# A change to a kernel

A Trainium2 kernel in raw Bass. Each change is traced through the code before it is run; then its result is given, and at the end why.

## The inputs

The reference program's inputs, by name, type and shape:

~~~text
x: float32 [4, 128, 512]
ctx_512: float32 [4, 2048, 256]
L0_xattn_Wq: float32 [512, 512]
L0_xattn_bq: float32 [512]
L0_xattn_Wk: float32 [256, 512]
L0_xattn_bk: float32 [512]
L0_xattn_Wv: float32 [256, 512]
L0_xattn_bv: float32 [512]
L0_attn_D: float32 [512]
L0_attn_Lambda_re: float32 [64]
L0_attn_Lambda_im: float32 [64]
L0_attn_log_dt: float32 [512]
L0_attn_W_re: float32 [512, 64]
L0_attn_W_im: float32 [512, 64]
L0_ffn_w_gate: float32 [512, 8]
L0_ffn_b_gate: float32 [8]
L0_ffn_W1: float32 [8, 512, 2048]
L0_ffn_b1: float32 [8, 2048]
L0_ffn_W2: float32 [8, 2048, 512]
L0_ffn_b2: float32 [8, 512]
~~~

## The kernel

This version passes the check below. Parts that the changes do not touch are left out, as marked.

~~~python
from contextlib import ExitStack
import concourse.bass as bass
from concourse import mybir
F32 = mybir.dt.float32
I32 = mybir.dt.int32
U32 = mybir.dt.uint32
ALU = mybir.AluOpType
ACT = mybir.ActivationFunctionType
AX = mybir.AxisListType.X
P = 128
NB, LQ, D = 4, 128, 512
LK, DC = 2048, 256
NS = 64
NE, DM = 8, 2048
DCH, CCH, MCH = D // P, DC // P, DM // P
KCH = LK // P
# ... lines 17 to 22 stand in the diff
NB2 = 4
NSLOT = 10
UNITS = 4
EPS = 1e-5
ROUND = 1.5 * 2.0 ** 23
TWO_PI = 6.283185307179586
TABLES = {}
# ... lines 30 to 40 stand in the diff
FILLS = [(S_BANK[d], ("wqk", d)) for d in range(DCH)] + [(O_BANK, ("bias",))]
# ... lines 42 to 48 stand in the diff
def _value_fills(b):
    return [(T2, ("anT", b)), (T0, ("av", b))]
def _freq_fills(b):
    return [(T1, ("uc", b)), (T2, ("us", b))]
def _time_fills(b):
# ... lines 54 to 78 stand in the diff
for _bank, _what in FILLS:
# ... lines 80 to 86 stand in the diff
    with ExitStack() as stack:
        def sb(name, shape, dt=F32):
            return stack.enter_context(nc.sbuf_tensor(name, shape, dt))
        def sem(name):
            return stack.enter_context(nc.semaphore(name))
        bank = stack.enter_context(nc.psum_tensor("bank", [P, 8, 512], F32))
        ring = sb("ring", [P, NSLOT, 4096])
        x_sb = sb("x_sb", [P, NB, D])
# ... lines 95 to 98 left out
        wri = late[:, 2 * D:4 * D].rearrange("p (k h) -> p k h", k=2)
        dt_sb = late[:, 4 * D:5 * D]
# ... lines 101 to 105 left out
        def table(name):
            lo, hi = TABLES[name]
            return tab[:, lo:hi]
        ident, ones = table("ident"), table("ones")
        ctx_sb = [ring[:, b, :].rearrange("p (k c) -> p k c", k=KCH) for b in range(NB)]
        a_sin = ring[:, 2:4, :].rearrange("p s (a h) -> p (s a) h", h=D)
        a_tab = ring[:, 6:8, :].rearrange("p s (a h) -> p (s a) h", h=D)
        b_tab = ring[:, 4, :].rearrange("p (b h) -> p b h", h=D)
        b_sin1 = ring[:, 5, :].rearrange("p (b h) -> p b h", h=D)
        k_parts = ring[:, 5, :].rearrange("p (b h) -> p b h", h=D)
        b_sin2 = work[:].rearrange("p (b h) -> p b h", h=D)
# ... lines 117 to 124 left out
        ctx_t = scratch[:, 4096:6144].rearrange("p (u c n) -> p u c n", u=2, c=CCH)
# ... lines 126 to 128 left out
        bv_sb = kfreq[:, 0, :]
# ... lines 130 to 133 left out
        round_v = hbuf[:].rearrange("p (a h) -> p a h", h=D)
        wv_sb = hbuf[:].rearrange("p (c n) -> p c n", c=CCH)
        hid_t = hbuf[:].rearrange("p (y m s) -> p y m s", y=2, m=HB_CH)
        round_g = small[:].rearrange("p (a h) -> p a h", h=D)
        k_time = small[:, 0:D]
# ... lines 139 to 141 left out
        b2_sb = [work[:, i * D:(i + 1) * D] for i in range(NB2)]
        hid, x_win_2d, y_raw = [work[:, 2048 + i * D:2560 + i * D] for i in range(2)], work[:, 3072:3584], work[:, 3584:4096]
        x_win = x_win_2d.rearrange("p (c n) -> p c n", c=DCH)
        y_tok = xn2
        _next = [0]
        def col(n):
# ... lines 148 to 154 stand in the diff
        bkq_sb = col(2 * DCH).rearrange("p (e k) -> p e k", k=2)
        bkq_prod, bkq_sum = col(DCH), col(1)
        qbias, wqb, q_bk = col(3), col(DCH), col(NB)
        qmax, rsum, nbias = col(NB * NQ), col(NB * NQ), col(NB)
        rmax, rmax_q, rtot = col(1), col(1), col(1)
# ... lines 160 to 180 left out
        win_i = icols[:, 0:NE + 1]
        off_i = icols[:, 9:17]
# ... lines 183 to 186 left out
        filled = [sem(f"bank{k}_filled") for k in range(8)]
        drained = [sem(f"bank{k}_drained") for k in range(8)]
        place_loaded = [sem(f"place{k}_loaded") for k in range(NSLOT)]
        params_loaded, tab_loaded, x_loaded = sem("params_loaded"), sem("tab_loaded"), sem("x_loaded")
        qk_loaded, bv_loaded, wri_loaded = sem("qk_loaded"), sem("bv_loaded"), sem("wri_loaded")
        wv_loaded, gate_loaded, d_loaded = sem("wv_loaded"), sem("gate_loaded"), sem("d_loaded")
        bias_loaded = sem("bias_loaded")
        b2_loaded = [sem(f"b2_{i}_loaded") for i in range(NB2)]
        dve_step = sem("dve_step")
        pool_step = sem("pool_step")
# ... lines 197 to 203 stand in the diff
        u_ready, spec_ready, xn2_ready = sem("u_ready"), sem("spec_ready"), sem("xn2_ready")
        hot_ready, lsub_ready, lexp_ready = sem("hot_ready"), sem("lsub_ready"), sem("lexp_ready")
        windows_ready, rows_ready = sem("windows_ready"), sem("rows_ready")
        onehot_ready, pad_ready, xw_ready = sem("onehot_ready"), sem("pad_ready"), sem("xw_ready")
        h_filled = [sem(f"h{p}_filled") for p in range(2)]
        h_copied = [sem(f"h{p}_copied") for p in range(2)]
        t_filled = [sem(f"t{p}_filled") for p in range(2)]
        h_ready = [sem(f"h{p}_ready") for p in range(2)]
        o_done = [sem(f"o{p}_done") for p in range(2)]
        y_copied, y_added, rows_sent = sem("y_copied"), sem("y_added"), sem("rows_sent")
        gathered = [sem(f"gathered{b}") for b in range(NB)]
        result_ready, result_sent = sem("result_ready"), sem("result_sent")
# ... lines 216 to 219 left out
        def after_fill(eng, what):
            b, n = FILL_NO[what]
            eng.wait_ge(filled[b], n)
# ... lines 223 to 232 left out
        def may_read(eng, what):
            after_fill(eng, what)
            return bank[:, FILL_NO[what][0], :]
        def did_read(ins, what):
            ins.then_inc(drained[FILL_NO[what][0]], 1)
        def sorted_tokens(eng, c, copy):
            src = may_read(eng, ("xs", c))
            did_read(copy(xs_t[:, c, 0:NB * P], src), ("xs", c))
        def window_row(offset, i):
            return nc.s_assert_within(offset + i * P, 0, NB * P,
                                      skip_runtime_bounds_check_because="windows cover only the tokens there are")
        def hidden_may_copy(eng, parity, w, k):
            eng.wait_ge(h_filled[parity], 2 * w + k + 3)
            eng.wait_ge(t_filled[parity], 2 * w + k + 1)
# ... lines 247 to 261 stand in the diff
                if u < 2:
                    src = w1[e].rearrange("(d p) m -> p d m", p=P)[:, :, u * 1024:(u + 1) * 1024]
                    dst = place.rearrange("p (d m) -> p d m", d=DCH)
                else:
                    src = w2[e].rearrange("(m p) n -> p m n", p=P)[:, (u - 2) * 8:(u - 1) * 8, :]
                    dst = place.rearrange("p (m n) -> p m n", m=8)
                sp.dma_start(dst, src).then_inc(place_loaded[weight_place(j)], 16)
            for j in range(NSLOT):
                if j == 0:
                    after_fill(sp, ("k1", 7))
# ... lines 272 to 276 left out
            sp.wait_ge(windows_ready, 1)
            last = [sp.value_load(win_i[0:1, e + 1:e + 2], min_val=0, max_val=MAXW) for e in range(NE)]
            def load_b2(e):
                sp.dma_start(b2_sb[e % NB2], b2[e].partition_broadcast(P)).then_inc(b2_loaded[e % NB2], 16)
# ... lines 281 to 283 left out
            for j in range(NSLOT, NE * UNITS):
                e, u = divmod(j - NSLOT, UNITS)
                if u == 0 and 1 <= e <= NE - NB2:
                    sp.wait_ge(y_added, last[e - 1] + 1)
                    sp.wait_ge(b2_loaded[e - 1], 16)
                    load_b2(e - 1 + NB2)
                sp.wait_ge((h_filled if u < 2 else o_done)[1], 2 * last[e] + 1 + u % 2)
                sp.wait_ge(place_loaded[weight_place(j)], 16 * (weight_count(j) - 1))
                load_unit(j)
            for b in range(NB):
                sp.wait_ge(result_ready, b + 1)
# ... lines 295 to 313 stand in the diff
            act.wait_ge(step_mag_ready, 1)
            for i in range(AH + BL):
# ... lines 316 to 333 stand in the diff
                    if b > 0:
                        after_fill(act, ("pT", b - 1, j))
                    src = may_read(act, ("s", b, j))
                    did_read(act.activation(probs[:, j * 512:(j + 1) * 512], src, ACT.Exp,
                                            bias=nbias[:, b:b + 1], accum_out=rsum[:, NQ * b + j:NQ * b + j + 1]),
                             ("s", b, j))
            def turned_gate_rows(b):
                src = may_read(act, ("x2T", b))
# ... lines 342 to 347 stand in the diff
                    if j % 2:
                        src = may_read(act, ("pT", b, j))
                        if b > 0:
                            after_fill(act, ("pv", b - 1))
# ... lines 352 to 376 stand in the diff
                        for k in range(2):
                            hidden_may_copy(act, 0, w, k)
                            act.activation(hid[0], bank[:, H_BANK[0], :], ACT.Identity).then_inc(h_copied[0], 1)
# ... lines 380 to 388 left out
                        act.activation(y_raw, bank[:, Y_BANK, :], ACT.Identity).then_inc(y_copied, 1)
        @block.vector
        def _(dve):
            steps = [0]
            def link(ins):
                steps[0] += 1
# ... lines 395 to 405 stand in the diff
                for i, t in enumerate(tiles):
                    link(dve.bn_stats(bn6, x_sb[:, t, :]))
                    link(dve.bn_aggr(mv[:, 2 * i:2 * i + 2], bn6))
                var = mv.rearrange("p (t k) -> p t k", k=2)[:, 0:n, 1:2]
                dve.tensor_scalar(var_eps[:, 0:n].unsqueeze(2), var, EPS, None, ALU.add).then_inc(var_ready, 1)
                norms[0] += 1
                dve.wait_ge(rstd_ready, norms[0])
                for i, t in enumerate(tiles):
# ... lines 414 to 421 stand in the diff
            for d in range(DCH):
                src = may_read(dve, ("wqk", d))
                dve.tensor_copy(wqk[:, d, :], src[:, 0:DC])
                did_read(dve.tensor_copy(wqb[:, d:d + 1], src[:, DC:DC + 1]), ("wqk", d))
            src = may_read(dve, ("bias",))
            did_read(dve.tensor_copy(qbias, src[:, 0:3]), ("bias",))
            for b in range(NB):
# ... lines 429 to 450 stand in the diff
                    if j >= 2:
                        after_fill(dve, ("s", b, j - 2))
                    elif b > 0:
                        after_fill(dve, ("s", b - 1, j + 2))
                    did_read(dve.tensor_copy(ctx_t[:, j % 2, c, :], src), ("ct", b, j, c))
            def quarter_max(b, j):
                src = may_read(dve, ("s", b, j))
                return dve.tensor_reduce(qmax[:, NQ * b + j:NQ * b + j + 1], src, AX, ALU.max)
            def row_bias(b):
# ... lines 460 to 482 stand in the diff
                own = table("own").unsqueeze(1).unsqueeze(1).to_broadcast([P, 8, BL, HG])
                for g in range(8):
                    src = may_read(dve, ("k1", g)).rearrange("p (g b h) -> p g b h", g=8, b=BL)
                    if g == 0:
                        dve.wait_ge(b_tab_ready, 1)
# ... lines 488 to 494 stand in the diff
                for i in range(2):
                    src = may_read(dve, ("k3", i))
                    did_read(dve.tensor_copy(kfreq[:, i, :], src), ("k3", i))
            def attention_out(b):
                src = may_read(dve, ("pv", b))
# ... lines 500 to 510 stand in the diff
                if b == 0:
                    dve.wait_ge(wr_done, 1)
                layer_norm([b], [u_sb]).then_inc(u_ready, 1)
            def freq_reads(b):
                uc, us = may_read(dve, ("uc", b)), may_read(dve, ("us", b))
                kc, ks = kfreq[:, 0, :], kfreq[:, 1, :]
                dve.tensor_tensor(prod1, uc, ks, ALU.mult)
                did_read(dve.tensor_tensor(y_cos, uc, kc, ALU.mult), ("uc", b))
                dve.tensor_tensor(prod2, us, ks, ALU.mult)
                did_read(dve.tensor_tensor(y_sin, us, kc, ALU.mult), ("us", b))
                after_read(dve, ("us", b))
                dve.tensor_tensor(y_cos, y_cos, prod2, ALU.subtract)
                dve.tensor_tensor(y_sin, y_sin, prod1, ALU.add).then_inc(spec_ready, 1)
# ... lines 524 to 528 left out
            def gate_reads(b):
                dve.wait_ge(gate_loaded, 32)
                src = may_read(dve, ("lg", b))
                did_read(dve.tensor_tensor(logits[:, b, :], src[:, 0:NE], bg_sb[:], ALU.add), ("lg", b))
            for b in range(NB):
                for j in range(NQ):
                    if j % 2 == 0:
                        src = may_read(dve, ("pT", b, j))
                        if b > 0:
                            after_fill(dve, ("pv", b - 1))
# ... lines 539 to 563 stand in the diff
            time_reads(3)
            gate_reads(3)
            def per_e(v):
                return v.unsqueeze(2).to_broadcast([P, NB, NE])
            after_read(dve, ("lg", 3))
            link(dve.tensor_reduce(lmax, logits, AX, ALU.max))
            link(dve.tensor_tensor(first, logits, per_e(lmax), ALU.is_equal))
            link(dve.tensor_tensor(first, first, table("rank_e").unsqueeze(1).to_broadcast([P, NB, NE]), ALU.mult))
            link(dve.tensor_reduce(fmax, first, AX, ALU.max))
            dve.tensor_tensor(hot, first, per_e(fmax), ALU.is_equal).then_inc(hot_ready, 1)
            dve.tensor_tensor(lsub, logits, per_e(lmax), ALU.subtract).then_inc(lsub_ready, 1)
# ... lines 575 to 588 left out
            dve.tensor_tensor(onehot.rearrange("p b (k s) -> p b k s", k=NB),
                              table("iota").unsqueeze(1).unsqueeze(1).to_broadcast([P, NB, NB, P]),
                              slot_k.unsqueeze(3).to_broadcast([P, NB, NB, P]), ALU.is_equal).then_inc(onehot_ready, 1)
            link(dve.tensor_scalar(nwin, nwin, ROUND, None, ALU.add))
            link(dve.tensor_scalar(nwin, nwin, ROUND, None, ALU.subtract))
            link(dve.tensor_tensor(cum_prod, before, nwin.unsqueeze(1).to_broadcast([P, NE + 1, NE]), ALU.mult))
            link(dve.tensor_reduce(cum9, cum_prod, AX, ALU.add))
            dve.tensor_copy(win_i, cum9).then_inc(windows_ready, 1)
            dve.tensor_copy(off_i, off9[:, 0:NE]).then_inc(windows_ready, 1)
            dve.tensor_copy(row_i, slot).then_inc(rows_ready, 1)
            one_ahead = [*h_copied, *t_filled, *h_ready, y_copied, y_added]
            for i, s in enumerate(one_ahead + 2 * (h_filled + o_done)):
                dve.memset(spare[:, i:i + 1], 0.0).then_inc(s, 1)
            dve.wait_ge(lexp_ready, 1)
# ... lines 603 to 621 stand in the diff
                            dve.tensor_copy(hid[1], bank[:, H_BANK[1], :]).then_inc(h_copied[1], 1)
                            dve.wait_ge(t_filled[1], 2 * w + k + 2)
                            dve.wait_ge(o_done[1], 2 * w + k + 2)
                            for i in range(HB_CH):
                                m = HB_CH * (2 * k + 1) + i
                                ins = dve.tensor_scalar(hid_t[:, 1, i, :], bank[:, T_BANK[1], i * P:(i + 1) * P],
                                                        b1_sb[:, e, m:m + 1], 0.0, ALU.add, ALU.max)
                            ins.then_inc(h_ready[1], 1)
            for b in range(NB):
                dve.wait_ge(gathered[b], 16)
                dve.scalar_tensor_tensor(out=x_sb[:, b, :], in0=y_tok[:, b, :], scalar=prob[:, b:b + 1],
                                         in1=x_sb[:, b, :], op0=ALU.mult, op1=ALU.add).then_inc(result_ready, 1)
        @block.gpsimd
        def _(pool):
            steps = [0]
            def link(ins):
                steps[0] += 1
                ins.then_inc(pool_step, 1)
                pool.wait_ge(pool_step, steps[0])
# ... lines 641 to 662 stand in the diff
            pool.wait_ge(b_sin_ready, 2)
# ... lines 664 to 669 stand in the diff
            bounds = [pool.value_load(win_i[0:1, e:e + 1], min_val=0, max_val=MAXW) for e in range(NE + 1)]
            offsets = [pool.value_load(off_i[0:1, e:e + 1], min_val=0, max_val=NB * P) for e in range(NE)]
            for e in range(NE):
                pool.wait_ge(b2_loaded[e % NB2], 16 * (e // NB2 + 1))
                with pool.If(bounds[e] < bounds[e + 1]):
                    with pool.Fori(bounds[e], bounds[e + 1]) as w:
                        first_row = window_row(offsets[e], w - bounds[e])
                        pool.wait_ge(y_copied, w + 2)
                        pool.wait_ge(rows_sent, 16 * w + 16)
                        pool.tensor_tensor(y_out, y_raw, b2_sb[e % NB2], ALU.add).then_inc(y_added, 1)
                        pool.wait_ge(y_added, w + 2)
                        pool.dma_start(y_rows[bass.ds(first_row, P), :], y_out).then_inc(rows_sent, 16)
            pool.wait_ge(rows_sent, 16 * bounds[NE] + 16)
# ... lines 683 to 689 left out
        def _(pe):
            def col_slice(c):
                return slice(c * P, (c + 1) * P)
            pe.wait_ge(qk_loaded, 48)
# ... lines 694 to 706 left out
            pe.wait_ge(tab_loaded, 16)
            pe.wait_ge(bkq_ready, 1)
            did_fill(pe.matmul(dst[:, 2:3], ones, bkq_sum, start=True, stop=True), ("bias",))
            pe.wait_ge(xn1_ready, 1)
# ... lines 711 to 730 left out
            def turn_context(b, j):
                if j == 0:
                    pe.wait_ge(place_loaded[b], 16)
                for c in range(CCH):
                    dst = may_fill(pe, ("ct", b, j, c))
                    for k in range(KPQ):
                        ins = pe.transpose(dst[:, col_slice(k)], ctx_sb[b][:, KPQ * j + k, col_slice(c)], ident)
                    did_fill(ins, ("ct", b, j, c))
# ... lines 739 to 760 left out
            def kernel_products():
                pe.wait_ge(a_tab_ready, 1)
                pe.wait_ge(b_tab_ready, 1)
                a_cols = a_tab.rearrange("p a (h g) -> p (a h) g", h=HG)
                b_cols = b_tab.rearrange("p b (h g) -> p (b h) g", h=HG)
                for g in range(8):
                    dst = may_fill(pe, ("k1", g))
                    for i in range(8):
                        ins = pe.matmul(dst[:, i * BL * HG:(i + 1) * BL * HG], a_cols[:, :, 8 * g + i],
                                        b_cols[:, :, 8 * g + i], start=True, stop=True)
                    did_fill(ins, ("k1", g))
                dst = may_fill(pe, ("k2",))
                after_read(pe, ("k1", 6))
                after_read(pe, ("k1", 7))
                pick = table("pick")
                for i in range(BL):
                    ins = pe.matmul(dst, pick[:, BL - 1 - i:BL - 1 - i + P], k_parts[:, i, :],
                                    start=i == 0, stop=i == BL - 1)
                did_fill(ins, ("k2",))
                after_read(pe, ("k2",))
                for i in range(2):
                    dst = may_fill(pe, ("k3", i))
                    did_fill(pe.matmul(dst, table(("cos_f", "sin_f")[i]), k_time, start=True, stop=True), ("k3", i))
            def values(b):
# ... lines 785 to 790 left out
                pe.wait_ge(wv_loaded, 16)
# ... lines 792 to 800 left out
            def to_time(b):
# ... lines 802 to 804 left out
                did_fill(pe.matmul(dst, table("sin_t"), y_sin, start=False, stop=True), ("y", b))
            def gate(b):
                pe.wait_ge(xn2_ready, b + 1)
                dst = may_fill(pe, ("x2T", b))
                for c in range(DCH):
                    ins = pe.transpose(dst[:, col_slice(c)], xn2[:, b, col_slice(c)], ident)
                did_fill(ins, ("x2T", b))
                dst = may_fill(pe, ("lg", b))
                pe.wait_ge(gate_loaded, 32)
                after_read(pe, ("x2T", b))
# ... lines 815 to 841 stand in the diff
            to_time(3)
            gate(3)
            dst = may_fill(pe, ("route",))
            pe.wait_ge(hot_ready, 1)
            for b in range(NB):
                for s in range(b + 1):
                    pe.matmul(dst[:, b * NE:(b + 1) * NE], ones if s < b else table("earlier"), hot[:, s, :],
# ... lines 849 to 888 left out
            pe.wait_ge(windows_ready, 2)
            bounds = [pe.value_load(win_i[0:1, e:e + 1], min_val=0, max_val=MAXW) for e in range(NE + 1)]
# ... lines 891 to 907 left out
def shape_tables():
    import numpy as np
    t = np.zeros((P, TABLE_COLS), np.float32)
    def put(name, value):
        lo, hi = TABLES[name]
        t[:, lo:hi] = value
    p = np.arange(P)
    angle = np.pi * (((2 * p[None, :] + 1) * p[:, None]) % (4 * P)) / (2 * P)
    put("ident", np.eye(P))
    put("ones", 1.0)
    put("cos_f", np.cos(angle))
    put("sin_f", np.sin(angle))
    put("cos_t", np.cos(angle.T) / P)
    put("sin_t", np.sin(angle.T) / P)
    put("pick", np.arange(P + BL - 1)[None, :] == (BL * (p // HG) + BL - 1)[:, None])
    put("own", np.arange(HG)[None, :] == (p % HG)[:, None])
    put("earlier", p[:, None] < p[None, :])
    put("iota", np.arange(P))
# ... lines 926 to 934 stand in the diff
    from concourse.bass_utils import run_bass_kernel_spmd
    g = {k: np.asarray(v) for k, v in inputs.items()}
    nc = bacc.Bacc("TRN2", target_bir_lowering=False, num_devices=1)
    w_re_t, w_im_t = g["L0_attn_W_re"].T, g["L0_attn_W_im"].T
    lam = np.stack([g["L0_attn_Lambda_re"], g["L0_attn_Lambda_im"]], 1)
    arrays = {
        "x": g["x"].reshape(NB * LQ, D),
# ... lines 942 to 945 left out
        "wv": g["L0_xattn_Wv"],
        "bv": g["L0_xattn_bv"],
        "log_dt": g["L0_attn_log_dt"],
        "w_ri": np.stack([np.concatenate([w_re_t, w_re_t]), np.concatenate([w_im_t, w_im_t])]),
        "lam": np.concatenate([lam, lam]),
        "d_skip": g["L0_attn_D"].reshape(1, D),
        "w_gate": g["L0_ffn_w_gate"],
        "b_gate": g["L0_ffn_b_gate"],
        "w1": g["L0_ffn_W1"],
# ... lines 955 to 960 stand in the diff
    args = [nc.dram_tensor(k, v.shape, mybir.dt.from_np(v.dtype), kind="ExternalInput").ap()
            for k, v in arrays.items()]
    out = nc.dram_tensor("out", (NB * LQ, D), F32, kind="ExternalOutput").ap()
    perceiver_layer(nc, *args, out)
    r = run_bass_kernel_spmd(nc, [arrays], core_ids=[0])
    return r.results[0]["out"].reshape(NB, LQ, D)
~~~

## The check

Each version is built for the chip and then run in the instruction-level simulator with its race detector on. The run must end, and the outputs must be finite and agree with the reference within bounds. A version can fail by a data race, a semaphore race, a deadlock, NaN or inf, wrong values, a read of memory that it has not written, or a refusal by the build. The simulator fills memory that was never written with NaN and refuses most reads of bytes that still belong to an earlier tile. The race detector takes semaphore waits and drains, with what follows from them, as order. Queue order serves between TensorE's matmuls and transposes, except in the row-tile case below; on another engine it does not order a compute instruction's write after an earlier compute instruction's read, whatever the distance. It also counts as data races, when nothing orders them, two engines on one PSUM bank and 32-partition quadrant, reads included; two matmuls from different row tiles of one tiling mode into one bank and quadrant; and two Pool instructions in which different Q7 cores both read or both write the same 16 partitions, the cores being counted from each operand's start partition. A wait on an engine's compute instruction covers its earlier compute instructions. Most reads of SBUF or PSUM bytes last written under another tensor's name are refused, padding included.

## Change 1, to the kernel above

~~~diff
--- before.py
+++ after.py
@@ -17,6 +17,7 @@
 NQ = 4
 KPQ = KCH // NQ
 AH, BL = 16, 8
+B_POOL = 4
 HG = P // AH
 MAXW = NE + (NB * LQ - NE) // P
 HB_CH = 4
@@ -30,11 +31,11 @@
 _at = 0
 for _name, _n in (("ident", P), ("ones", P), ("cos_f", P), ("sin_f", P), ("cos_t", P), ("sin_t", P),
                   ("pick", P + BL - 1), ("own", HG), ("earlier", P), ("iota", P), ("blocks", NB), ("rank_e", NE),
-                  ("before_e", (NE + 1) * NE), ("steps", AH + BL), ("phase", 3)):
+                  ("before_e", (NE + 1) * NE)):
     TABLES[_name] = (_at, _at + _n)
     _at += _n
 TABLE_COLS = _at
-COLS = 144
+COLS = 171
 S_BANK = [0, 1, 2, 3]
 T0, T1, T2, O_BANK = 4, 5, 6, 7
 H_BANK, T_BANK, Y_BANK = (4, 5), (6, 7), 0
@@ -42,7 +43,9 @@
 FILLS += [((T0, T1, T2, T0)[b], ("xnT", b)) for b in range(NB)]
 FILLS += [(S_BANK[c], ("q", c)) for c in range(CCH)] + [(O_BANK, ("qb",))]
 def _context_fills(b, j):
-    return [(T0, ("ct", b, j, 0)), (T1, ("ct", b, j, 1)), (S_BANK[j], ("s", b, j))]
+    return [(T0, ("ct", b, j, 0)), (T1, ("ct", b, j, 1))]
+def _score_fills(b, j):
+    return (_context_fills(b, j + 1) if j + 1 < NQ else []) + [(S_BANK[j], ("s", b, j))]
 def _kernel_fills():
     out = [((T0, T1)[g % 2], ("k1", g)) for g in range(8)]
     return out + [(T2, ("k2",)), (T0, ("k3", 0)), (T1, ("k3", 1))]
@@ -54,25 +57,29 @@
     return [(T0, ("y", b))]
 def _gate_fills(b):
     return [(T1, ("x2T", b)), (T2, ("lg", b))]
+FILLS += _context_fills(0, 0)
 for _j in range(NQ):
-    FILLS += _context_fills(0, _j)
+    FILLS += _score_fills(0, _j)
+FILLS += _context_fills(1, 0)
 for _b in range(NB):
     for _j in range(NQ):
         FILLS.append((T2, ("pT", _b, _j)))
         if _b + 1 < NB:
-            FILLS += _context_fills(_b + 1, _j)
-    if _b == 1:
-        FILLS += _kernel_fills()
+            FILLS += _score_fills(_b + 1, _j)
+    if _b + 2 < NB:
+        FILLS += _context_fills(_b + 2, 0)
     if _b >= 1:
         FILLS += _value_fills(_b - 1)
     if _b >= 2:
         FILLS += _time_fills(_b - 2)
     FILLS.append((O_BANK, ("pv", _b)))
+    if _b == 1:
+        FILLS += _kernel_fills()
     if _b >= 1:
         FILLS += _freq_fills(_b - 1)
-    if _b >= 2:
-        FILLS += _gate_fills(_b - 2)
-FILLS += (_value_fills(3) + _time_fills(2) + _freq_fills(3) + _gate_fills(2) + _time_fills(3)
+    if _b == 2:
+        FILLS += _gate_fills(0)
+FILLS += (_value_fills(3) + _gate_fills(1) + _time_fills(2) + _freq_fills(3) + _gate_fills(2) + _time_fills(3)
           + _gate_fills(3) + [(T0, ("route",))] + [(S_BANK[c], ("xs", c)) for c in range(DCH)])
 FILL_NO = {}
 FILL_COUNT = [0] * 8
@@ -80,7 +87,7 @@
     FILL_COUNT[_bank] += 1
     FILL_NO[_what] = (_bank, FILL_COUNT[_bank])
 def perceiver_layer(nc, x, ctx, wq_t, wk_t, bkq, wv, bv, log_dt, w_ri, lam, d_skip,
-                    w_gate, b_gate, w1, b1, w2, b2, tables, out):
+                    w_gate, b_gate, w1, b1, w2, b2, times, tables, out):
     x_rows = x.rearrange("(b t) h -> t b h", t=P)
     out_rows = out.rearrange("(b t) h -> t b h", t=P)
     y_rows = nc.dram_tensor("y_rows", ((NB + 1) * P, D), F32, kind="Internal").ap()
@@ -148,7 +155,8 @@
             _next[0] += n
             assert _next[0] <= COLS
             return cols[:, _next[0] - n:_next[0]]
-        lam_c, decay = col(2), col(1)
+        lam_c, decay, times_c = col(2), col(1), col(AH + BL + 3)
+        step_l, phase_c = times_c[:, 0:AH + BL], times_c[:, AH + BL:]
         step_mag, step_ph = col(AH + BL), col(AH + BL)
         bn6, mv = col(6), col(2 * NB)
         rstd, var_eps, m_half = col(NB), col(NB), col(NB)
@@ -197,7 +205,9 @@
         dt_ready, step_mag_ready, step_ph_ready = sem("dt_ready"), sem("step_mag_ready"), sem("step_ph_ready")
         half_ready, zeros_ready, mags_ready = sem("half_ready"), sem("zeros_ready"), sem("mags_ready")
         a_phase_ready, b_phase_ready = sem("a_phase_ready"), sem("b_phase_ready")
-        a_sin_ready, b_sin_ready, wr_done = sem("a_sin_ready"), sem("b_sin_ready"), sem("wr_done")
+        b_phase_end_ready = sem("b_phase_end_ready")
+        a_sin_ready, b_sin_ready = sem("a_sin_ready"), sem("b_sin_ready")
+        wr_done, wi_done = sem("wr_done"), sem("wi_done")
         a_tab_ready, b_tab_ready = sem("a_tab_ready"), sem("b_tab_ready")
         var_ready, rstd_ready = sem("var_ready"), sem("rstd_ready")
         xn1_ready, bkq_ready, rmax_ready = sem("xn1_ready"), sem("bkq_ready"), sem("rmax_ready")
@@ -247,15 +257,16 @@
         block = stack.enter_context(nc.Block())
         @block.sync
         def _(sp):
-            sp.dma_start(x_sb[:], x_rows).then_inc(x_loaded, 16)
             sp.dma_start(wk_sb, wk_t.rearrange("(e p) c -> p e c", p=P)).then_inc(qk_loaded, 16)
             sp.dma_start(wq_sb, wq_t.rearrange("(e p) d -> p e d", p=P)).then_inc(qk_loaded, 16)
+            sp.dma_start(x_sb[:], x_rows).then_inc(x_loaded, 16)
             for b in range(NB):
                 if b == 2:
+                    sp.wait_ge(b_phase_end_ready, (BL - B_POOL) // 2)
+                    sp.dma_start(wv_sb, wv.rearrange("(c p) n -> p c n", p=P)).then_inc(wv_loaded, 16)
                     sp.wait_ge(a_tab_ready, 1)
                 sp.dma_start(ring[:, b, :], ctx[b].rearrange("(p k) c -> p (k c)", p=P)) \
                     .then_inc(place_loaded[b], 16)
-            sp.dma_start(wv_sb, wv.rearrange("(c p) n -> p c n", p=P)).then_inc(wv_loaded, 16)
             def load_unit(j):
                 e, u = divmod(j, UNITS)
                 place = ring[:, weight_place(j), :]
@@ -295,19 +306,20 @@
                 sp.dma_start(out_rows[:, b, :], x_sb[:, b, :]).then_inc(result_sent, 16)
             sp.wait_ge(result_sent, 16 * NB)
             sp.dma_start(cols[:, 0:2], lam).then_inc(params_loaded, 16)
-            sp.wait_ge(params_loaded, 48)
+            sp.wait_ge(params_loaded, 64)
         @block.scalar
         def _(act):
             act.dma_start(lam_c, lam).then_inc(params_loaded, 16)
             act.dma_start(dt_sb, log_dt.partition_broadcast(P)).then_inc(params_loaded, 16)
+            act.dma_start(times_c, times).then_inc(params_loaded, 16)
+            act.dma_start(bkq_sb, bkq.rearrange("(e p) k -> p e k", p=P)).then_inc(qk_loaded, 16)
             act.dma_start(tab[:], tables).then_inc(tab_loaded, 16)
+            act.dma_start(wri, w_ri.rearrange("k n h -> n k h")).then_inc(wri_loaded, 16)
             act.dma_start(bv_sb, bv.partition_broadcast(P)).then_inc(bv_loaded, 16)
-            act.dma_start(bkq_sb, bkq.rearrange("(e p) k -> p e k", p=P)).then_inc(qk_loaded, 16)
-            act.dma_start(wri, w_ri.rearrange("k n h -> n k h")).then_inc(wri_loaded, 16)
             act.dma_start(wg_sb[:], w_gate.rearrange("(c p) e -> p c e", p=P)).then_inc(gate_loaded, 16)
             act.dma_start(bg_sb[:], b_gate.partition_broadcast(P)).then_inc(gate_loaded, 16)
             act.dma_start(d_sb, d_skip).then_inc(d_loaded, 16)
-            act.wait_ge(params_loaded, 32)
+            act.wait_ge(params_loaded, 48)
             act.activation(decay, lam_c[:, 0:1], ACT.Exp).then_inc(dt_ready, 1)
             act.activation(dt_sb, dt_sb, ACT.Exp).then_inc(dt_ready, 1)
             act.wait_ge(dt_ready, 2)
@@ -316,18 +328,29 @@
                 dst = a_tab[:, i, :] if i < AH else b_tab[:, i - AH, :]
                 ins = act.activation(dst, dt_sb, ACT.Exp, scale=step_mag[:, i:i + 1])
             ins.then_inc(mags_ready, 1)
+            def a_sines(i):
+                act.wait_ge(a_phase_ready, 2 * i + 2)
+                sines = a_sin[:, 4 * i:4 * i + 4, :]
+                act.activation(sines, sines, ACT.Sin, scale=-TWO_PI).then_inc(a_sin_ready, 1)
+            def b_sines(i):
+                if i < 3:
+                    act.wait_ge(b_phase_ready, 2 * i + 2)
+                else:
+                    act.wait_ge(b_phase_end_ready, (BL - B_POOL) // 2)
+                sines = (b_sin1, b_sin2)[i // 2][:, 4 * (i % 2):4 * (i % 2) + 4, :]
+                act.activation(sines, sines, ACT.Sin, scale=-TWO_PI).then_inc(b_sin_ready, 1)
+            a_sines(0)
+            b_sines(0)
+            a_sines(1)
+            b_sines(1)
             after_read(act, ("bias",))
             for c in range(CCH):
                 src = may_read(act, ("q", c))
                 did_read(act.activation(q_t[:, c, :], src, ACT.Identity, bias=qbias[:, c:c + 1]), ("q", c))
-            for i in range(4):
-                act.wait_ge(a_phase_ready, 2 * i + 2)
-                sines = a_sin[:, 4 * i:4 * i + 4, :]
-                act.activation(sines, sines, ACT.Sin, scale=-TWO_PI).then_inc(a_sin_ready, 1)
-            for i in range(4):
-                act.wait_ge(b_phase_ready, 2 * i + 2)
-                sines = (b_sin1, b_sin2)[i // 2][:, 4 * (i % 2):4 * (i % 2) + 4, :]
-                act.activation(sines, sines, ACT.Sin, scale=-TWO_PI).then_inc(b_sin_ready, 1)
+            a_sines(2)
+            b_sines(2)
+            a_sines(3)
+            b_sines(3)
             def softmax_exp(b):
                 act.wait_ge(rmax_ready, b + 1)
                 for j in range(NQ):
@@ -342,6 +365,11 @@
                 if b > 0:
                     after_fill(act, ("lg", b - 1))
                 did_read(act.activation(xn2_t, src.rearrange("p (c n) -> p c n", c=DCH), ACT.Identity), ("x2T", b))
+            def context_copy(b, j):
+                src = may_read(act, ("ct", b, j, 1))
+                after_fill(act, ("s", b, j - 2) if j >= 2 else ("s", b - 1, j + 2))
+                did_read(act.activation(ctx_t[:, j % 2, 1, :], src, ACT.Identity), ("ct", b, j, 1))
+            context_copy(1, 0)
             softmax_exp(0)
             for b in range(NB):
                 for j in range(NQ):
@@ -352,25 +380,26 @@
                         did_read(act.activation(probs_t[:, KPQ * j:KPQ * j + KPQ, :],
                                                 src.rearrange("p (k n) -> p k n", k=KPQ), ACT.Identity),
                                  ("pT", b, j))
-                    if b + 1 < NB:
-                        src = may_read(act, ("ct", b + 1, j, 1))
-                        after_fill(act, ("s", b + 1, j - 2) if j >= 2 else ("s", b, j + 2))
-                        did_read(act.activation(ctx_t[:, j % 2, 1, :], src, ACT.Identity), ("ct", b + 1, j, 1))
+                    if b + 1 < NB and j + 1 < NQ:
+                        context_copy(b + 1, j + 1)
+                if b + 2 < NB:
+                    context_copy(b + 2, 0)
                 if b + 1 < NB:
                     softmax_exp(b + 1)
-                if b >= 2:
-                    turned_gate_rows(b - 2)
+                if b == 2:
+                    turned_gate_rows(0)
+            turned_gate_rows(1)
             turned_gate_rows(2)
             turned_gate_rows(3)
             after_fill(act, ("k3", 1))
             act.dma_start(b1_sb, b1).then_inc(bias_loaded, 16)
             act.wait_ge(lsub_ready, 1)
             act.activation(lexp, lsub, ACT.Exp).then_inc(lexp_ready, 1)
+            act.wait_ge(windows_ready, 2)
+            bounds = [act.value_load(win_i[0:1, e:e + 1], min_val=0, max_val=MAXW) for e in range(NE + 1)]
             for c in range(0, DCH, 2):
                 sorted_tokens(act, c, lambda dst, src: act.activation(dst, src, ACT.Identity))
             act.wait_ge(bias_loaded, 16)
-            act.wait_ge(windows_ready, 2)
-            bounds = [act.value_load(win_i[0:1, e:e + 1], min_val=0, max_val=MAXW) for e in range(NE + 1)]
             for e in range(NE):
                 with act.If(bounds[e] < bounds[e + 1]):
                     with act.Fori(bounds[e], bounds[e + 1]) as w:
@@ -395,11 +424,20 @@
                 ins.then_inc(dve_step, 1)
                 dve.wait_ge(dve_step, steps[0])
             dve.memset(m_half, -0.5).then_inc(half_ready, 1)
-            dve.wait_ge(tab_loaded, 16)
             dve.wait_ge(dt_ready, 2)
-            dve.tensor_scalar(step_mag, table("steps"), decay, -1.0, ALU.mult, ALU.mult).then_inc(step_mag_ready, 1)
-            dve.tensor_scalar(step_ph, table("steps"), lam_c[:, 1:2], 1.0 / TWO_PI, ALU.mult, ALU.mult) \
+            dve.tensor_scalar(step_mag, step_l, decay, -1.0, ALU.mult, ALU.mult).then_inc(step_mag_ready, 1)
+            dve.tensor_scalar(step_ph, step_l, lam_c[:, 1:2], 1.0 / TWO_PI, ALU.mult, ALU.mult) \
                 .then_inc(step_ph_ready, 1)
+            def phases(turns, first_step, shift, ready):
+                for k in range(2):
+                    ins = dve.tensor_scalar(turns[:, k, :], dt_sb, step_ph[:, first_step + k:first_step + k + 1], shift,
+                                            ALU.mult, ALU.add)
+                link(ins)
+                link(dve.tensor_scalar(round_v, turns, ROUND, None, ALU.add))
+                dve.scalar_tensor_tensor(out=turns, in0=round_v, scalar=ROUND, in1=turns, op0=ALU.subtract,
+                                         op1=ALU.subtract).then_inc(ready, 1)
+            def a_phases(i):
+                phases(a_sin[:, 2 * i:2 * i + 2, :], 2 * i, phase_c[:, 0:1], a_phase_ready)
             norms = [0]
             def layer_norm(tiles, dst):
                 n = len(tiles)
@@ -414,8 +452,13 @@
                     ins = dve.tensor_scalar(dst[i], x_sb[:, t, :], mv[:, 2 * i:2 * i + 1], rstd[:, i:i + 1],
                                             ALU.subtract, ALU.mult)
                 return ins
+            dve.wait_ge(step_ph_ready, 1)
+            for i in range(2):
+                a_phases(i)
             dve.wait_ge(x_loaded, 16)
             layer_norm(range(NB), [xn1[:, b, :] for b in range(NB)]).then_inc(xn1_ready, 1)
+            a_phases(2)
+            a_phases(3)
             dve.wait_ge(qk_loaded, 48)
             link(dve.tensor_tensor(bkq_prod, bkq_sb[:, :, 0], bkq_sb[:, :, 1], ALU.mult))
             dve.tensor_reduce(bkq_sum, bkq_prod, AX, ALU.add).then_inc(bkq_ready, 1)
@@ -429,22 +472,17 @@
                 src = may_read(dve, ("xnT", b))
                 did_read(dve.tensor_copy(xn1_t[:, :, b * P:(b + 1) * P], src.rearrange("p (c n) -> p c n", c=DCH)),
                          ("xnT", b))
-            dve.wait_ge(xn1_ready, 1)
-            dve.wait_ge(bv_loaded, 16)
-            link(dve.tensor_tensor(x_sb[:], x_sb[:], bv_sb.unsqueeze(1).to_broadcast([P, NB, D]), ALU.add))
+            for i in range(4, AH // 2):
+                a_phases(i)
+            for r in range(B_POOL, BL, 2):
+                phases(b_sin2[:, r:r + 2, :], AH + r, phase_c[:, 2:3], b_phase_end_ready)
+            def value_bias():
+                dve.wait_ge(xn1_ready, 1)
+                dve.wait_ge(bv_loaded, 16)
+                link(dve.tensor_tensor(x_sb[:], x_sb[:], bv_sb.unsqueeze(1).to_broadcast([P, NB, D]), ALU.add))
             src = may_read(dve, ("qb",))
             after_read(dve, ("bias",))
             did_read(dve.tensor_scalar(q_bk, src[:, 0:NB], qbias[:, 2:3], None, ALU.add), ("qb",))
-            dve.wait_ge(step_ph_ready, 1)
-            for i in range(AH // 2):
-                turns = a_sin[:, 2 * i:2 * i + 2, :]
-                for a in (2 * i, 2 * i + 1):
-                    ins = dve.tensor_scalar(a_sin[:, a, :], dt_sb, step_ph[:, a:a + 1], table("phase")[:, 0:1],
-                                            ALU.mult, ALU.add)
-                link(ins)
-                link(dve.tensor_scalar(round_v, turns, ROUND, None, ALU.add))
-                dve.scalar_tensor_tensor(out=turns, in0=round_v, scalar=ROUND, in1=turns, op0=ALU.subtract,
-                                         op1=ALU.subtract).then_inc(a_phase_ready, 1)
             def context_read(b, j):
                 for c in range(CCH if b == 0 else 1):
                     src = may_read(dve, ("ct", b, j, c))
@@ -460,23 +498,16 @@
                 link(dve.tensor_reduce(rmax, qmax[:, NQ * b:NQ * b + NQ], AX, ALU.max))
                 link(dve.tensor_tensor(rmax_q, rmax, q_bk[:, b:b + 1], ALU.add))
                 dve.tensor_tensor(nbias[:, b:b + 1], q_bk[:, b:b + 1], rmax_q, ALU.subtract).then_inc(rmax_ready, 1)
+            context_read(0, 0)
             for j in range(NQ):
-                context_read(0, j)
-                if j > 0:
-                    quarter_max(0, j - 1)
-            link(quarter_max(0, NQ - 1))
+                if j + 1 < NQ:
+                    context_read(0, j + 1)
+                ins = quarter_max(0, j)
+            link(ins)
             row_bias(0)
-            dve.wait_ge(mags_ready, 1)
-            for i in range(4):
-                dve.wait_ge(a_sin_ready, i + 1)
-                rows = slice(4 * i, 4 * i + 4)
-                ins = dve.tensor_tensor(a_tab[:, rows, :], a_tab[:, rows, :], a_sin[:, rows, :], ALU.mult)
-            ins.then_inc(a_tab_ready, 1)
+            context_read(1, 0)
             def b_table():
-                dve.wait_ge(b_sin_ready, 4)
-                dve.wait_ge(wri_loaded, 16)
-                link(dve.tensor_tensor(b_sin2, b_sin2, wri[:, 1, :].unsqueeze(1).to_broadcast([P, BL, D]), ALU.mult))
-                dve.wait_ge(wr_done, 1)
+                dve.wait_ge(wi_done, 1)
                 link(dve.tensor_tensor(b_sin1, b_sin1, b_sin2, ALU.add))
                 dve.tensor_tensor(b_tab, b_tab, b_sin1, ALU.mult).then_inc(b_tab_ready, 1)
             def kernel_reads():
@@ -488,7 +519,7 @@
                     dst = k_parts.rearrange("p b (h g) -> p g b h", h=HG)[:, 8 * g:8 * g + 8, :, :]
                     did_read(dve.tensor_tensor(dst, src, own, ALU.mult), ("k1", g))
                 src = may_read(dve, ("k2",))
-                dve.wait_ge(b_phase_ready, 8)
+                dve.wait_ge(b_phase_ready, (BL + B_POOL) // 2)
                 link(dve.tensor_copy(k_time, src))
                 dve.wait_ge(d_loaded, 16)
                 did_read(dve.tensor_tensor(k_time[0:1, :], k_time[0:1, :], d_sb, ALU.add), ("k2",))
@@ -500,11 +531,12 @@
                 link(dve.tensor_reduce(rtot, rsum[:, NQ * b:NQ * b + NQ], AX, ALU.add))
                 link(dve.reciprocal(rtot, rtot))
                 if b == 0:
-                    dve.wait_ge(b_phase_ready, 8)
+                    dve.wait_ge(b_phase_ready, (BL + B_POOL) // 2)
                 did_read(dve.tensor_scalar(an, src[:, 0:DC], rtot, None, ALU.mult), ("pv", b))
-            def value_reads(b):
+            def values_turned(b):
                 src = may_read(dve, ("anT", b))
                 did_read(dve.tensor_copy(an_t, src[:, 0:DC].rearrange("p (c n) -> p c n", c=CCH)), ("anT", b))
+            def values_added(b):
                 src = may_read(dve, ("av", b))
                 did_read(dve.tensor_tensor(x_sb[:, b, :], src, x_sb[:, b, :], ALU.add), ("av", b))
                 after_read(dve, ("av", b))
@@ -539,25 +571,34 @@
                         did_read(dve.tensor_copy(probs_t[:, KPQ * j:KPQ * j + KPQ, :],
                                                  src.rearrange("p (k n) -> p k n", k=KPQ)), ("pT", b, j))
                     if b + 1 < NB:
-                        context_read(b + 1, j)
+                        if j + 1 < NQ:
+                            context_read(b + 1, j + 1)
                         ins = quarter_max(b + 1, j)
                 if b + 1 < NB:
                     link(ins)
                     row_bias(b + 1)
+                if b + 2 < NB:
+                    context_read(b + 2, 0)
                 if b == 0:
+                    value_bias()
+                if b >= 1:
+                    values_turned(b - 1)
+                    values_added(b - 1)
+                if b == 1:
                     b_table()
-                if b == 1:
-                    kernel_reads()
-                if b >= 1:
-                    value_reads(b - 1)
                 if b >= 2:
                     time_reads(b - 2)
                 attention_out(b)
+                if b == 1:
+                    kernel_reads()
+                if b == 3:
+                    values_turned(3)
                 if b >= 1:
                     freq_reads(b - 1)
-                if b >= 2:
-                    gate_reads(b - 2)
-            value_reads(3)
+                if b == 2:
+                    gate_reads(0)
+            values_added(3)
+            gate_reads(1)
             time_reads(2)
             freq_reads(3)
             gate_reads(2)
@@ -603,19 +644,22 @@
             link(dve.tensor_reduce(psum_e, lexp, AX, ALU.add))
             link(dve.reciprocal(prob, psum_e))
             dve.memset(xs_t[:, :, NB * P:], 0.0).then_inc(pad_ready, 1)
+            dve.wait_ge(windows_ready, 2)
+            bounds = [dve.value_load(win_i[0:1, 0:1], min_val=0, max_val=MAXW)]
+            bounds.append(dve.value_load(win_i[0:1, 1:2], min_val=0, max_val=MAXW))
             for c in range(1, DCH, 2):
                 sorted_tokens(dve, c, dve.tensor_copy)
             for c in range(DCH):
                 after_read(dve, ("xs", c))
             dve.wait_ge(pad_ready, 1)
-            dve.wait_ge(windows_ready, 2)
-            bounds = [dve.value_load(win_i[0:1, e:e + 1], min_val=0, max_val=MAXW) for e in range(NE + 1)]
-            offsets = [dve.value_load(off_i[0:1, e:e + 1], min_val=0, max_val=NB * P) for e in range(NE)]
             dve.wait_ge(bias_loaded, 16)
             for e in range(NE):
+                if e > 0:
+                    bounds.append(dve.value_load(win_i[0:1, e + 1:e + 2], min_val=0, max_val=MAXW))
+                offset = dve.value_load(off_i[0:1, e:e + 1], min_val=0, max_val=NB * P)
                 with dve.If(bounds[e] < bounds[e + 1]):
                     with dve.Fori(bounds[e], bounds[e + 1]) as w:
-                        first_row = window_row(offsets[e], w - bounds[e])
+                        first_row = window_row(offset, w - bounds[e])
                         dve.tensor_copy(x_win, xs_t[:, :, bass.ds(first_row, P)]).then_inc(xw_ready, 1)
                         for k in range(2):
                             hidden_may_copy(dve, 1, w, k)
@@ -641,22 +685,22 @@
             def inverse_root(k):
                 pool.wait_ge(var_ready, k)
                 pool.tensor_tensor(rstd, var_eps, m_half, ALU.pow).then_inc(rstd_ready, 1)
-            pool.wait_ge(half_ready, 1)
-            inverse_root(1)
-            pool.wait_ge(tab_loaded, 16)
             pool.wait_ge(dt_ready, 2)
             pool.wait_ge(step_ph_ready, 1)
-            for i in range(2 * BL // 2):
+            for i in range((BL + B_POOL) // 2):
+                if i == 2:
+                    pool.wait_ge(half_ready, 1)
+                    inverse_root(1)
                 dst, r = (b_sin1, b_sin2)[i // 4], 2 * (i % 4)
                 turns = dst[:, r:r + 2, :]
                 for k in (r, r + 1):
                     ins = pool.tensor_scalar(dst[:, k, :], dt_sb, step_ph[:, AH + k:AH + k + 1],
-                                             table("phase")[:, 1 + i // 4:2 + i // 4], ALU.mult, ALU.add)
+                                             phase_c[:, 1 + i // 4:2 + i // 4], ALU.mult, ALU.add)
                 link(ins)
                 link(pool.tensor_scalar(round_g, turns, ROUND, 1.0, ALU.add, ALU.mult))
                 link(pool.tensor_scalar(round_g, round_g, -ROUND, 1.0, ALU.add, ALU.mult))
                 pool.tensor_tensor(turns, round_g, turns, ALU.subtract).then_inc(b_phase_ready, 1)
-            pool.wait_ge(b_phase_ready, 2 * BL // 2)
+            pool.wait_ge(b_phase_ready, (BL + B_POOL) // 2)
             pool.memset(y_out, 0.0).then_inc(zeros_ready, 1)
             pool.wait_ge(zeros_ready, 1)
             pool.dma_start(y_rows[NB * P:, :], y_out).then_inc(rows_sent, 16)
@@ -664,6 +708,15 @@
             pool.wait_ge(wri_loaded, 16)
             pool.tensor_tensor(b_sin1, b_sin1, wri[:, 0, :].unsqueeze(1).to_broadcast([P, BL, D]), ALU.mult) \
                 .then_inc(wr_done, 1)
+            pool.wait_ge(mags_ready, 1)
+            for i in range(4):
+                pool.wait_ge(a_sin_ready, i + 1)
+                rows = slice(4 * i, 4 * i + 4)
+                ins = pool.tensor_tensor(a_tab[:, rows, :], a_tab[:, rows, :], a_sin[:, rows, :], ALU.mult)
+            ins.then_inc(a_tab_ready, 1)
+            pool.wait_ge(b_sin_ready, 4)
+            pool.tensor_tensor(b_sin2, b_sin2, wri[:, 1, :].unsqueeze(1).to_broadcast([P, BL, D]), ALU.mult) \
+                .then_inc(wi_done, 1)
             for k in range(2 * NB):
                 inverse_root(k + 2)
             pool.wait_ge(windows_ready, 2)
@@ -815,27 +868,34 @@
                 for c in range(DCH):
                     ins = pe.matmul(dst[:, 0:NE], xn2_t[:, c, :], wg_sb[:, c, :], start=c == 0, stop=c == DCH - 1)
                 did_fill(ins, ("lg", b))
+            turn_context(0, 0)
             for j in range(NQ):
-                turn_context(0, j)
+                if j + 1 < NQ:
+                    turn_context(0, j + 1)
                 scores(0, j)
+            turn_context(1, 0)
             for b in range(NB):
                 for j in range(NQ):
                     turn_probs(b, j)
                     if b + 1 < NB:
-                        turn_context(b + 1, j)
+                        if j + 1 < NQ:
+                            turn_context(b + 1, j + 1)
                         scores(b + 1, j)
-                if b == 1:
-                    kernel_products()
+                if b + 2 < NB:
+                    turn_context(b + 2, 0)
                 if b >= 1:
                     values(b - 1)
                 if b >= 2:
                     to_time(b - 2)
                 probs_context(b)
+                if b == 1:
+                    kernel_products()
                 if b >= 1:
                     to_frequency(b - 1)
-                if b >= 2:
-                    gate(b - 2)
+                if b == 2:
+                    gate(0)
             values(3)
+            gate(1)
             to_time(2)
             to_frequency(3)
             gate(2)
@@ -926,9 +986,13 @@
     put("blocks", P * np.arange(NB))
     put("rank_e", NE - np.arange(NE))
     put("before_e", (np.arange(NE)[None, :] < np.arange(NE + 1)[:, None]).ravel())
-    put("steps", np.concatenate([BL * np.arange(AH), np.arange(BL)]))
-    put("phase", np.where(p[:, None] < NS, [[0.25, 0.25, 0.5]], [[0.0, 0.5, 0.75]]))
     return t
+def time_tables():
+    import numpy as np
+    p = np.arange(P)
+    times = np.tile(np.concatenate([BL * np.arange(AH), np.arange(BL)]), (P, 1))
+    turns = np.where(p[:, None] < NS, [[0.25, 0.25, 0.5]], [[0.0, 0.5, 0.75]])
+    return np.concatenate([times, turns], 1).astype(np.float32)
 def kernel(**inputs):
     import numpy as np
     import concourse.bacc as bacc
@@ -955,6 +1019,7 @@
         "b1": g["L0_ffn_b1"].reshape(NE, MCH, P).transpose(2, 0, 1),
         "w2": g["L0_ffn_W2"],
         "b2": g["L0_ffn_b2"],
+        "times": time_tables(),
         "tables": shape_tables(),
     }
     arrays = {f"in_{k}": np.ascontiguousarray(v) for k, v in arrays.items()}
~~~

### Trace

1. Hunks in order.
- `B_POOL = 4`; `steps`/`phase` leave the tables; COLS 144 -> 171.
- FILLS: the context fills run one quarter ahead (T0, T1); kernel fills follow pv(1); gate fills move.
- New operand `times`, `times_c = col(27)`; new semaphores `b_phase_end_ready`, `wi_done`.
- SP: x is loaded third; wv goes before ctx[2], behind `b_phase_end_ready`; final params wait 64.
- ACT: DMA order, params wait 48, sines interleaved with the q copies, `context_copy` ahead, gate rows moved, bounds loaded earlier.
- DVE: a phases earlier, half of b_sin2's phases added, `value_bias` moved, a_tab product removed, value reads split and reordered, register loads spread out.
- Pool: 6 phase trips, a_tab and b_sin2 products added.
- PE: context turned ahead, kernel, gate and value calls reordered. Host: `time_tables`.

2. Columns. Is `times_c` the right size? AH + BL + 3 = 16 + 8 + 3 = 27, and 144 + 27 = 171. The host array is [128, 24 + 3], so the DMA shapes agree. `params_loaded` receives 3 × 16 = 48 before ACT's wait and 64 after the last SP load. DVE reads `step_l` after `dt_ready` 2, which ACT raises after the 48. This closes.

3. Phases. Pool trips i = 0..3 write b_sin1 rows 0..7, and i = 4, 5 write b_sin2 rows 0..3. DVE runs r = 4, 6 on b_sin2 rows 4..7, with steps AH + 4 to AH + 7 and `phase_c[:, 2:3]`, the column Pool uses for i // 4 = 1. The counts are (8 + 4) // 2 = 6 and (8 - 4) // 2 = 2. ACT's `b_sines(2)` waits for 6 and `b_sines(3)` for the end count 2. `a_sines(3)` waits for 8, which DVE reaches with trips 0..7. Pool's `b_sin_ready` 2 means `b_sines(0)` and `b_sines(1)`, the whole of b_sin1. All agree.

4. Shared hbuf. Can wv land on `round_v`? Both are views of hbuf. SP waits for `b_phase_end_ready` 2, raised by DVE's last `scalar_tensor_tensor` that reads `round_v`; that wait covers the earlier a trips. Between DVE trips, `link(ins)` waits on an instruction issued after the previous reader, so rewriting `round_v` is ordered. Whether xn1, wk_sb or wq_sb share bytes with a_sin or hbuf stands in left-out lines, so nothing is claimed there.

5. Removed DVE wait on `mags_ready`. Is b_tab still ordered? Pool does `pool.wait_ge(mags_ready, 1)` and later raises `wi_done`; `b_table` waits for `wi_done`. That also covers `wr_done` on the same engine and `b_sin_ready` 4. The Pool operands are float32 SBUF tiles, so the Trainium skill's ban on PSUM for GpSimd (PSUM page) is not touched. SP reloads places 2 and 3 only after `a_tab_ready`, raised behind the four Pool reads of a_sin.

6. Startup cycle? Pool stops at i == 2 for `var_ready` 1. DVE reaches it after a phases 0 and 1 and x's load. ACT's `a_sines(0)` needs a_phase 2 and `b_sines(0)` needs b_phase 2, both earlier. `a_sines(1)` needs a_phase 4, from trips 2 and 3 after the norm, which waits only for Pool's root. The q copies free their banks afterwards, and DVE's trips 4..7 do not wait for them. No cycle.

7. Context pipeline, first trips. FILLS: ct(0,0); then ct(0,1), s(0,0); ct(0,2), s(0,1); ct(0,3), s(0,2); s(0,3); ct(1,0). PE issues `turn_context(0, 0)`, then in the loop `turn_context(0, j + 1)` and `scores(0, j)`, then `turn_context(1, 0)`: the same order. DVE's `context_read(0, 2)` waits for s(0,0), which PE issues before turning ct(0,3). ACT's `context_copy(1, 0)` waits for ct(1,0,1) and s(0,2), both issued by PE before it needs exp(0). This closes.

8. Trip b = 1. PE: ct(3,0), values(0), probs_context(1), kernel_products, to_frequency(0). DVE: context_read(3,0), values_turned(0), values_added(0), b_table, attention_out(1), kernel_reads, freq_reads(0). Each bank is drained in the order it is filled: T2 goes anT(0), k2, us(0). `value_bias` at b = 0 adds bv to x_sb before values_added(0) and reads kfreq[:, 0, :] before k3 writes it. DVE's norm in values_added(0) needs rstd 2, behind Pool's two products; those need only the sines and mags that ACT has issued before its softmax work. No cycle.

9. Trip b = 2. T2 gets pT(2, ·), anT(1), us(1), lg(0). DVE reads anT(1), then us(1) in `freq_reads(1)`, then lg(0). ACT's `turned_gate_rows(0)` follows `softmax_exp(3)`, whose row bias DVE has already raised. Closed.

10. Trip b = 3. FILLS for T2: pT(3,0..3), anT(2) from `_value_fills(2)`, us(2) from `_freq_fills(2)`; after the loop, `_value_fills(3)` puts ("anT", 3) on T2. So anT(3) is the T2 fill right after us(2).
PE in this trip: values(2), to_time(1), probs_context(3), to_frequency(2), and after the loop values(3).
DVE in this trip: values_turned(2), values_added(2), time_reads(1), attention_out(3), then

`if b == 3: values_turned(3)`
`if b >= 1: freq_reads(b - 1)`

Does `values_turned(3)` reach its fill before DVE has released us(2)? It begins `src = may_read(dve, ("anT", b))`, and `after_fill` does `eng.wait_ge(filled[b], n)`. With us(2) as T2 fill number m, this wait is for filled[6] >= m + 1. After to_frequency(2), filled[6] stands at m.

11. What must happen for fill m + 1? PE must fill bank 6 again, over us(2). The only release of us(2) is in `freq_reads(2)`: `did_read(dve.tensor_tensor(y_sin, us, kc, ALU.mult), ("us", b))`, which stands behind the blocked wait in DVE's stream. The body of `may_fill` is left out. Its printed counterpart, `did_read`, increments `drained[...]` once for each fill's release, and PE calls `may_fill` before every printed fill. If that call holds PE until the previous fill of the bank is drained, PE waits for drained[6] = m while DVE waits for filled[6] = m + 1.

12. Can another engine break it? ACT never reads anT or us, and no other printed code increments drained[6] for us(2). The wait is on the count of one bank, and uc sits on T1, so releasing uc does not help. Double buffering is absent because both names map to bank 6. The cycle depends on no timing: DVE always reaches `values_turned(3)` before `freq_reads(2)`. In the form before the change, DVE read value 3 after the loop, behind `freq_reads(2)`, as PE's order requires.

13. Remaining places. In the tail DVE does values_added(3), gate_reads(1), time_reads(2), freq_reads(3), matching PE's order. The DVE bounds and offset loads stand behind `windows_ready` 2, and e = 7 loads win_i column 8, within its nine. ACT's earlier bounds load has the same wait. No further fault shows.

14. Weighing. The early phases, the Pool products and the one-quarter lead close on their counts. The DVE/PE cycle on bank 6 at b = 3 is met on every schedule, and no printed earlier step fails. The forecast is a hang: DVE waits for anT(3) while PE waits for us(2) to be read.

Verdict before the run: it deadlocks (chance of passing: 4 in 100).

### Result

The version deadlocked.

~~~text
DeadlockException: Deadlock detected!
simulate(): machine quiescent with 9 timeline(s) still parked — deadlock:
  Core 0: PE waits for DVE, DVE waits for PE.
  The program has branches, so an instruction said to be still to come may never run.
  Core 0: PE is stuck at I-3196 (EventSemaphore, just before kernel.py:841): bank6_drained (Sem114) is 24 and must be >= 25. DVE I-1302 (TensorCopy, kernel.py:538) would add 1, but DVE is stuck at it; 5 more instructions would add to it.
  Core 0: DVE is stuck at I-1302 (TensorCopy, kernel.py:538): bank6_filled (Sem106) is 25 and must be >= 26. PE I-3198 (Matmult, kernel.py:841) would add 1, but comes 2 instructions after I-3196, where PE is stuck; 4 more instructions would add to it.
  Core 0: ACT is stuck at I-460 (EventSemaphore, just before kernel.py:367): bank5_filled (Sem105) is 26 and must be >= 27. PE I-3209 (Matmult, kernel.py:863) would add 1, but comes 10 instructions after I-3196, where PE is stuck; 3 more instructions would add to it.
  Core 0: SP is stuck at I-80 (TensorLoad, kernel.py:289): windows_ready (Sem168) is 0 and must be >= 1. DVE I-1394 (TensorCopy, kernel.py:637) would add 1, but comes 54 instructions after I-1302, where DVE is stuck; 1 more instruction would add to it.
  Core 0: PL is stuck at I-2075 (TensorTensor, kernel.py:687): var_ready (Sem157) is 6 and mu
~~~

## Trying a fix

Steps 10 and 11 found it. Bank 6's fill 25 is us(2) and fill 26 is anT(3): PE needs bank6_drained 25, which `freq_reads(2)` owes, while DVE in `values_turned(3)` needs bank6_filled 26. DVE must read us(2) first, matching FILLS and PE.

~~~diff
--- before.py
+++ after.py
@@ -592,8 +592,8 @@
                 if b == 1:
                     kernel_reads()
+                if b >= 1:
+                    freq_reads(b - 1)
                 if b == 3:
                     values_turned(3)
-                if b >= 1:
-                    freq_reads(b - 1)
                 if b == 2:
                     gate_reads(0)
~~~

DVE now releases us(2) as drain 25 before it waits for fill 26, so PE can turn anT(3) and then go on to x2T(1), ACT's fill 27 of bank 5. No count or allocation changes, and `values_added(3)` still follows. The risk is a later hang or race in the reordered tail, or an overlap in left-out lines that the hang hid; the printed bank orders agree there. Chance of passing: 88 in 100.

The patched version passed the check.

The run confirms that it is enough for DVE to release us(2) before it asks for anT(3), and the reordered tail passed too; the patched version was not run on a chip. The patch cures the cycle with one swap. It gives up reading anT(3) ahead of us(2), so `values_turned(3)` now directly precedes `values_added(3)`, and the split has no work between its halves. Putting anT(3) on a bank whose earlier fills are all drained by then is another place to mend.

## Why change 1 failed

The deciding rule comes from the code and the message: a bank is refilled only after its previous fill is drained, and each engine here waits in its own program order. Before the change `value_reads(3)` stood after the loop, behind `freq_reads(2)`, which protected the same bank assignment. A chip would hang too: the Trainium skill's page Debugging Trainium Hangs names unsatisfiable semaphore waits as a cause.

The trace in hindsight. The forecast was right, and steps 10 to 12 decided it. The m of step 10 is 25: one `xnT`, sixteen `pT`, one `k2`, `anT` 0 to 2, `us` 0 to 2 and one `lg`. Step 11 rested on the left-out body of `may_fill`; the result settles that doubt, since PE is stopped at an EventSemaphore on the bank's drained count. Step 4 left the sharing of bytes with xn1, wk_sb and wq_sb open; the deadlock did not settle it, but the patched version passed with the race detector on. That run also reached the later places of step 13, and no second fault showed.

To carry over. When a change moves one engine's read of a single-buffered bank ahead of its read of that bank's previous fill, list the bank's fills in order and check that the engine has drained each fill it owes before it waits for a later fill of that bank.
